# A change to a kernel

A Trainium2 kernel in raw Bass. Each change is traced through the code before it is run; then its result is given, and at the end why.

## The inputs

From the reference program:

~~~python
kernel_name = 'mk_perceiver_d1_seqx_r2_b2b66c'
~~~

The reference program's inputs, by name, type and shape:

~~~text
x: float32 [1, 256, 512]
ctx_1024: float32 [1, 25088, 512]
L0_xattn_Wq: float32 [512, 512]
L0_xattn_Wk: float32 [512, 512]
L0_xattn_Wv: float32 [512, 512]
L0_xattn_Wo: float32 [512, 512]
L0_attn_Wqk: float32 [512, 1024]
L0_attn_bqk: float32 [1024]
L0_attn_Wv: float32 [512, 512]
L0_attn_bv: float32 [512]
L0_attn_Wn: float32 [512, 16]
L0_attn_bn: float32 [16]
L0_attn_Wo: float32 [512, 512]
L0_attn_bo: float32 [512]
L0_ffn_w1_w: float32 [2048, 512]
L0_ffn_w1_s: float32 [2048]
L0_ffn_w2_w: float32 [2048, 512]
L0_ffn_w2_s: float32 [2048]
L0_ffn_h1_w: float32 [2048, 2048]
L0_ffn_h1_s: float32 [2048]
L0_ffn_h2_w: float32 [2048, 2048]
L0_ffn_h2_s: float32 [2048]
L0_ffn_w3_w: float32 [512, 2048]
L0_ffn_w3_s: float32 [512]
~~~

## The kernel

This version passes the check below. Parts that the changes do not touch are left out, as marked.

~~~python
from contextlib import ExitStack
import numpy as np
import concourse.bass as bass
from concourse import mybir
F32 = mybir.dt.float32
F32R = mybir.dt.float32r
I32 = mybir.dt.int32
BF16 = mybir.dt.bfloat16
ALU = mybir.AluOpType
ACT = mybir.ActivationFunctionType
P = 128
L = 256
E = 512
S = 25088
H = 16
D = E // H
# ... lines 17 to 20 left out
HG = P // D
# ... lines 22 to 26 left out
HS = CH // 2
# ... lines 28 to 30 left out
def f32(ap):
    return ap.bitcast(F32)
class Chain:
    def __init__(self, engine, sem):
        self.engine, self.sem, self.n = engine, sem, 0
# ... lines 36 to 40 left out
        self.engine.wait_ge(self.sem, n)
class Layernorm:
    def __init__(self, nc, dve, x, xn, stats, mv, chain, var_ready, sd_ready, done, xn_ready):
        self.nc, self.dve, self.x, self.xn, self.stats, self.mv = nc, dve, x, xn, stats, mv
        self.chain, self.var_ready, self.sd_ready, self.done, self.xn_ready = chain, var_ready, sd_ready, done, xn_ready
    def moments(self, a):
        nc, mv = self.nc, self.mv
        self.chain.wait(self.chain.add(nc.vector.bn_stats(self.stats[:, a, :], self.x[:, a, :])))
        self.chain.wait(self.chain.add(nc.vector.bn_aggr(mv[:, a, 0:2], self.stats[:, a, :])))
        nc.vector.tensor_scalar_add(mv[:, a, 2:3], mv[:, a, 1:2], EPS).then_inc(self.var_ready, 1)
    def normalised(self, a):
        nc, mv = self.nc, self.mv
        self.dve.wait_ge(self.sd_ready, self.done + a + 1)
        self.chain.wait(self.chain.add(nc.vector.reciprocal(mv[:, a, 3:4], mv[:, a, 2:3])))
        nc.vector.tensor_scalar(self.xn[:, a, :], self.x[:, a, :], mv[:, a, 0:1], mv[:, a, 3:4],
                                ALU.subtract, ALU.mult).then_inc(self.xn_ready, 1)
def roots(nc, act, mv, var_ready, sd_ready, done):
    for a in range(LT):
        act.wait_ge(var_ready, done + a + 1)
        nc.scalar.activation(mv[:, a, 2:3], mv[:, a, 2:3], ACT.Sqrt).then_inc(sd_ready, 1)
def table(nc, keep, function):
    one = keep["one"]
    keep["tables"] += 1
    nc.scalar.activation(one[:, keep["tables"]:keep["tables"] + 1], one[:, 0:1], function)
def keep_clock(nc, keep, to, n):
    zeros = keep["zeros"]
    for _ in range(n):
        nc.tensor.matmul(to, zeros[:, 0:P], zeros[:], start=True, stop=True, skip_group_check=True)
def cross_attention(nc, x, ctxT, wqT, wkT, wvT, woT, wqk, wv, bv, wo, w_all, biases, keep):
    ident, x1, qst, next_weights = keep["ident"], keep["x1"], keep["rows"][0], keep["weights"][1]
    with ExitStack() as stack:
        def sb(name, shape, dt=F32):
            return stack.enter_context(nc.sbuf_tensor(name, shape, dt))
        def sem(name):
            return stack.enter_context(nc.semaphore(name))
        first_w = keep["weights"][0][:, :, :, :].rearrange("p a k n -> p (a k n)").rearrange(
            "p (i k h n) -> p i k h n", i=8, k=2, h=2)
        def gap(name, floats):
            sb(name, [P, floats])
        gap("before_x_combos", 64)
        xc = sb("x_combos", [P, 7, 2, 2, HS], F32R)
        gap("before_more_weights", 16)
        more_w = sb("more_weights", [P, 7, 2, 2, HE], F32R)
        wk, wv_c = [first_w[:, i] for i in range(7)], [more_w[:, i] for i in range(7)]
        raw, tmp = sb("ctx_raw", [P, KE, CH]), sb("x_sum", [P, 2, HS])
        gap("before_k_stack", 48)
        kst, kst_f32 = keep["two_types"](stack, "k_stack", [P, 2, 2, HG, 2, HS])
        parts_r, parts = keep["two_types"](stack, "parts", [P, 4, 2, HS])
        kc, vt = parts[:, 0:3], parts[:, 3]
        kr_hi, kr_lo = sb("k_rows_hi", [P, 2, 2, HS], F32R), sb("k_rows_lo", [P, 2, 2, HS], F32R)
        v_r, v = keep["two_types"](stack, "v", [P, 2, TC, E])
        probs = sb("probs", [P, RING_U, HG * L])
        stats, mv = sb("ln_stats", [P, LT, 6]), sb("ln_mv", [P, LT, 4])
        zeros = keep["zeros"]
        piece, bias, bits = next_weights[:, 3, 2:4, :].bitcast(I32), tmp[:].rearrange("p k n -> p (k n)"), keep["bits"]
        oT, wo_sb = v[:, 0, 0:2, :].rearrange("p a n -> p (a n)").rearrange("p (g l) -> p g l", g=G), raw
        def as_rows(ap):
            return ap.rearrange("p a b -> p (a b)").rearrange("p (k n) -> p k n", k=KE)
        wk_raw, wv_raw = as_rows(probs[:, 0:2, :]), as_rows(probs[:, 2:4, :])
        wq_raw = as_rows(probs[:, 6:8, :])
        x_sb = probs[:, 4, :].rearrange("p (a n) -> p a n", a=LT)
        xn = probs[:, 5, :].rearrange("p (a n) -> p a n", a=LT)
        spare = kst_f32[:, 1, :, :, :, :].rearrange("p i j r n -> p (i j r n)")
        wk_sum = spare[:, 0:2048].rearrange("p (i k n) -> p i k n", i=4, k=2)
        xnT = spare[:, 2048:3072].rearrange("p (k l) -> p k l", k=KE)
        wv_sum = probs[:, 4:6, :].rearrange("p a b -> p (a b)").rearrange("p (i k n) -> p i k n", i=4, k=2)
        qr_hi, qr_lo = (parts_r[:, 2 * b:2 * b + 2, :, :].rearrange("p a r n -> p (a r n)") for b in range(2))
        def as_groups(rows):
            return f32(rows).rearrange("p (g l) -> p g l", g=G)
        w21 = v_r[:, 1, :, :].rearrange("p a n -> p (a n)").rearrange("p (w k b n) -> p w k b n", w=2, k=2, b=2)
        sc = [stack.enter_context(nc.psum_tensor(f"sc{i}", [P, HG * L], F32)) for i in range(2)]
        kp = stack.enter_context(nc.psum_tensor("kp", [P, CH], F32))
        vp = stack.enter_context(nc.psum_tensor("vp", [P, E], F32))
        acc = stack.enter_context(nc.psum_tensor("acc", [P, G, L], F32))
        k2, v2 = (p[:].rearrange("p (r n) -> p r n", r=2) for p in (kp, vp))
        k0 = (k2, sc[0][:, 0:CH].rearrange("p (r n) -> p r n", r=2), k2, k2)
        x_loaded, wq_loaded, wo_loaded = sem("x_loaded"), sem("wq_loaded"), sem("wox_loaded")
        wv_loaded, ctx_loaded = sem("wv_loaded"), sem("ctx_loaded")
        wk_loaded, ctx0_loaded = [sem(f"wk_loaded{i}") for i in range(2)], [sem(f"ctx0_loaded{i}") for i in range(2)]
        ident_zero, const_ready, chain = sem("ident_zero"), sem("const_ready"), sem("dve_chain")
# ... lines 121 to 126 stand in the diff
        wk_summed, wv_summed = sem("wk_summed"), sem("wv_summed")
        wk_hi, wv_hi, wk_ready, wv_ready = sem("wk_hi"), sem("wv_hi"), sem("wk_ready"), sem("wv_ready")
        x_step, x_hi, x_ready = sem("x_step"), sem("x_hi"), sem("x_ready")
        k_made, kt_saved, k11_hi, k11_lo = sem("k_made"), sem("kt_saved"), sem("k11_hi"), sem("k11_lo")
        k_sum, k_hi, k_lo = sem("k_sum"), sem("k_hi"), sem("k_lo")
        hi_moved, lo_moved = [sem(f"hi_moved{q}") for q in range(4)], [sem(f"lo_moved{q}") for q in range(4)]
        hi_twice = [sem(f"hi_twice{q}") for q in range(4)]
        x0_hi, x0_ready = sem("x0_hi"), sem("x0_ready")
        k0_made, v0_made, v0_saved = sem("k0_made"), sem("v0_made"), sem("v0_saved")
        v_made, vt_saved, v11_saved, v_sum = sem("v_made"), sem("vt_saved"), sem("v11_saved"), sem("v_sum")
        scores_ready, probs_ready, probs_used = sem("scores_ready"), sem("probs_ready"), sem("probs_used")
        piece_loaded = [sem(f"piece_loaded{i}") for i in range(2)]
        piece_used = sem("piece_used")
        o_saved, o_projected, x1_ready = sem("o_saved"), sem("o_projected"), sem("x1_ready")
        block = stack.enter_context(nc.Block())
        x_rows = x[0].rearrange("(a p) n -> p a n", p=P)
        SCALE = float(D) ** -0.5
        MOVED = HG * 16
        def quarter(w, i, j):
            return w[:, 2 * j:2 * j + 2, HE * i:HE * (i + 1)]
        FIRST_W, COMBOS = ((0, 0), (0, 1), (1, 0), (1, 1)), (6, 3, 4, 7)
        def w_part(w, w_of, lower_left, s, n):
            if n <= 4:
                i, j = FIRST_W[n - 1]
                return quarter(w, i, j), (w_of[0], w_of[1], w21[:, lower_left], w_of[4])[n - 1]
            return s[:, n - 5], w_of[COMBOS[n - 5] - 1]
        X0 = ((0, 0, 1), (1, 0, 2), (0, 1, 6), (1, 1, 7))
        def x0_part(n):
            k, j, slot = X0[n - 1]
            return quarter(raw, j, k), xc[:, slot - 1]
        def x_source(r, i):
            b11, b12, b21, b22 = (quarter(r, j, k) for k in range(2) for j in range(2))
            return (b11, b21, tmp[:], b12, tmp[:], b11, b22)[i - 1]
        QUADRANT = ((0, 0), (1, 0), (1, 1), (0, 1))
        def v_at(par, q):
            i, j = QUADRANT[q]
            return v[:, par, 2 * j:2 * j + 2, HE * i:HE * (i + 1)]
        BY_HALF = [(t, g) for half, groups in enumerate(((0, 1, 2, 3), (2, 3, 0, 1))) for pair in (groups[:2], groups[2:])
                   for t in (2 * half, 2 * half + 1) for g in pair]
        GROUPS_DONE = (2, 3, 0, 1)
        N = TC * G
        PLACE = (4, 5, 2, 3, 6, 7, 8, 0, 1)
        def unit_of(par, n):
            return n + N * (1 - par)
        def place(par, n):
            return PLACE[unit_of(par, n) % RING_U]
        def weighed_of(par, n):
            u = unit_of(par, n)
            before = u - RING_U if u >= RING_U else max(w for w in range(2 * N) if w % RING_U == u) - 2 * N
            return before + 1 - N * (1 - par)
        SUMS = {3: ("t", 3), 4: ("t", 2), 5: ("t", 1), 6: (2, 2), 7: (3, 3)}
        K_PART = {"t": 0, 1: 0, 2: 2, 3: 1}
        LOOPED = (NC - 5) // 2 * 2
        assert LOOPED == UNITS and UNIT == TC * PIECE
        def chunks(engine, one):
            def flags(c):
                return c == 0, c + 1 < NC, c + 2 < NC, False
            one(0, 0, *flags(0))
            with engine.Fori(0, LOOPED // 2) as i:
                one(i * 2 + 1, 1, False, True, True, True)
                one(i * 2 + 2, 0, False, True, True, True)
            for c in range(LOOPED + 1, NC):
                one(c, c % 2, *flags(c))
        @block.sync
        def _(sp):
            for half in range(2):
                at = slice(2 * half, 2 * half + 2)
                sp.dma_start(wk_raw[:, at, :], wkT[:, at, :]).then_inc(wk_loaded[half], 16)
                sp.dma_start(raw[:, at, :], ctxT[0][:, at, :]).then_inc(ctx0_loaded[half], 16)
            sp.wait_ge(wk_loaded[0], 16)
            sp.dma_start(wv_raw, wvT).then_inc(wv_loaded, 16)
            sp.wait_ge(ctx0_loaded[0], 16)
            sp.dma_start(x_sb, x_rows).then_inc(x_loaded, 16)
            sp.wait_ge(wk_loaded[1], 16)
            sp.dma_start(wq_raw, wqT).then_inc(wq_loaded, 16)
            def stack_rows(m, q, free=False):
                i, half = QUADRANT[q]
                to, at = f32(kst[:, half, i, :, :, :]), q % 2
                if q == 0:
                    sp.wait_ge(k11_hi, m + 1)
                else:
                    sp.wait_ge(k_hi, m * 3 + q)
                for j in range(HG):
                    sp.dma_start(to[0:D, j, :, :], f32(kr_hi[D * j:D * (j + 1), at, :, :])).then_inc(hi_moved[q], 16)
                if q == 0:
                    sp.wait_ge(k11_lo, m + 1)
                else:
                    sp.wait_ge(k_lo, m * 3 + q)
                for j in range(HG):
                    sp.dma_start(to[D:2 * D, j, :, :], f32(kr_lo[D * j:D * (j + 1), at, :, :])).then_inc(lo_moved[q], 16)
                if q == 2 and free:
                    sp.wait_ge(scores_ready, m * (TC * G))
                sp.wait_ge(hi_moved[q], m * MOVED + MOVED)
                sp.dma_start(to[2 * D:3 * D], to[0:D]).then_inc(hi_twice[q], 16)
            def stack_queries():
                to = f32(qst[:, :, :, :])
                sp.wait_ge(q_hi, 1)
                for j in range(HG):
                    sp.dma_start(to[0:D, j, :, :], as_groups(qr_hi)[D * j:D * (j + 1)]).then_inc(q_stacked, 16)
                sp.wait_ge(q_lo, 1)
                for j in range(2):
                    sp.dma_start(to[2 * D:3 * D, j, :, :], as_groups(qr_lo)[D * j:D * (j + 1)]).then_inc(q_stacked, 16)
            stack_rows(0, 0)
            stack_rows(0, 1)
            sp.wait_ge(x0_ready, 4)
            sp.dma_start(raw[:], ctxT[1]).then_inc(ctx_loaded, 16)
            stack_queries()
            sp.wait_ge(wk_ready, 8)
            for q in range(2, 4):
                stack_rows(0, q)
            sp.dma_start(x1[:], x_rows).then_inc(x_loaded, 16)
            wn, bqk, bn = biases
            sp.dma_start(keep["wn"][:], wn).then_inc(keep["bias_loaded"], 16)
            sp.dma_start(keep["bqk"][:], bqk).then_inc(keep["bias_loaded"], 16)
            sp.dma_start(keep["bn"][:], bn).then_inc(keep["bias_loaded"], 16)
            def one(c, par, first, k_next, split_next, looped):
                m = c + 1
                if k_next:
                    for q in range(4):
                        stack_rows(m, q, True)
            chunks(sp, one)
            sp.wait_ge(x_ready, 7 * (NC - 1))
            sp.dma_start(wo_sb[:], woT).then_inc(wo_loaded, 16)
            sp.wait_ge(k_made, (NC - 1) * 7)
            sp.dma_start(next_weights[:, 0, :, :], wv).then_inc(keep["wv_loaded"], 16)
            sp.dma_start(next_weights[:, 1, :, :], wqk[:, :, 0:E]).then_inc(keep["wqk_loaded"], 16)
            sp.dma_start(next_weights[:, 2, :, :], wqk[:, :, E:2 * E]).then_inc(keep["wqk_loaded"], 16)
            sp.dma_start(next_weights[:, 3, :, :], wo).then_inc(keep["wo_loaded"], 16)
            sp.dma_start(bias, bv.partition_broadcast(P)).then_inc(bv_loaded, 16)
        @block.gpsimd
        def _(pool):
            nc.gpsimd.memset(keep["one"][:, 0:1], 1.0).then_inc(one_ready, 1)
            nc.gpsimd.memset(zeros[:], 0.0).then_inc(zeros_ready, 1)
            nc.gpsimd.memset(bits[:], 0).then_inc(piece_used, 1)
            nc.gpsimd.memset(ident[:], 0.0).then_inc(ident_zero, 1)
# ... lines 262 to 267 stand in the diff
            table(nc, keep, ACT.Sqrt)
            def queries_from(a):
                act.wait_ge(xnT_made, a + 1)
                nc.scalar.activation(xnT[:, :, a * P:(a + 1) * P], sc[1][:, a * E:(a + 1) * E].rearrange(
                    "p (k l) -> p k l", k=KE), ACT.Copy).then_inc(xnT_ready, 1)
            def sigmoid(c, par, n, at, first):
                t, g = at
                act.wait_ge(scores_ready, c * (TC * G) + (n + 1))
                if not first:
                    act.wait_ge(probs_used, c * N + weighed_of(par, n))
                elif n >= RING_U:
                    act.wait_ge(probs_used, weighed_of(par, n))
                elif t == 0:
                    act.wait_ge(wv_ready if g >= 2 else wk_ready, 8)
                nc.scalar.activation(probs[:, place(par, n), :], sc[g % 2][:], ACT.Sigmoid).then_inc(probs_ready, 1)
            def k_part(m):
                act.wait_ge(k_made, (m - 1) * 7 + 1)
                nc.scalar.activation(kc[:, 0, :, :], k2, ACT.Copy).then_inc(kt_saved, 1)
            def v_part(m):
                act.wait_ge(v_made, (m - 1) * 7 + 1)
                nc.scalar.activation(vt[:], v2, ACT.Copy).then_inc(vt_saved, 1)
            def k_first(m, first=False):
                act.wait_ge(k_made, (m - 1) * 7 + 2)
                if not first:
                    act.wait_ge(hi_moved[2], m * MOVED)
                nc.scalar.activation(kr_hi[:, 0, :, :], k2, ACT.Copy).then_inc(k11_hi, 1)
            def v_first(m, par):
                act.wait_ge(v_made, (m - 1) * 7 + 2)
                nc.scalar.activation(v_at(par, 0), v2, ACT.Copy).then_inc(v11_saved, 1)
            def wk_round(n):
                if n <= 4:
                    act.wait_ge(wk_loaded[FIRST_W[n - 1][1]], 16)
                else:
                    act.wait_ge(wk_summed, n - 4)
                source, to = w_part(wk_raw, wk, 0, wk_sum, n)
                nc.scalar.activation(to[:, :, 0, :], source, ACT.Copy).then_inc(wk_hi, 1)
            def wv_round(n):
                act.wait_ge(wv_loaded, 16)
                if n > 4:
                    act.wait_ge(wv_summed, n - 4)
                source, to = w_part(wv_raw, wv_c, 1, wv_sum, n)
                nc.scalar.activation(to[:, :, 0, :], source, ACT.Copy).then_inc(wv_hi, 1)
            def x0_round(n):
                act.wait_ge(ctx0_loaded[X0[n - 1][0]], 16)
                source, to = x0_part(n)
                nc.scalar.activation(to[:, :, 0, :], source, ACT.Copy).then_inc(x0_hi, 1)
            def k0_part(q):
                act.wait_ge(k0_made, q + 1)
                if q >= 2:
                    act.wait_ge(hi_moved[q - 2], MOVED)
                nc.scalar.activation(kr_hi[:, q % 2, :, :], k0[q], ACT.Copy).then_inc(k_hi if q else k11_hi, 1)
            def v0_part(q):
                act.wait_ge(v0_made, q + 1)
                nc.scalar.activation(v_at(0, q), v2, ACT.Copy).then_inc(v0_saved, 1)
            wk_round(1)
            x0_round(1)
            wk_round(2)
            x0_round(2)
            wk_round(3)
            wk_round(4)
            wv_round(1)
            wv_round(2)
            wv_round(3)
            k0_part(0)
            wv_round(4)
            roots(nc, act, mv, var_ready, sd_ready, 0)
            x0_round(3)
            x0_round(4)
            k0_part(1)
            v0_part(0)
            for a in range(LT):
                queries_from(a)
            table(nc, keep, ACT.Sigmoid)
            v0_part(1)
            for n in range(5, 9):
                wk_round(n)
            for n in range(5, 9):
                wv_round(n)
            act.wait_ge(q_made, 1)
            nc.scalar.activation(qr_hi, sc[0][:], ACT.Copy, scale=SCALE).then_inc(q_hi, 1)
            to = f32(qst[:, :, :, :])
            act.wait_ge(q_hi, 1)
            for j in range(HG):
                nc.scalar.dma_start(to[D:2 * D, j, :, :], as_groups(qr_hi)[D * j:D * (j + 1)]).then_inc(q_stacked, 16)
            k0_part(2)
            act.wait_ge(q_lo, 1)
            for j in range(2, HG):
                nc.scalar.dma_start(to[2 * D:3 * D, j, :, :], as_groups(qr_lo)[D * j:D * (j + 1)]).then_inc(q_stacked, 16)
# ... lines 356 to 390 left out
        def _(dve):
# ... lines 392 to 422 left out
            def wk_rest(n):
                dve.wait_ge(wk_hi, n)
                source, to = w_part(wk_raw, wk, 0, wk_sum, n)
                nc.vector.tensor_tensor(to[:, :, 1, :], source, f32(to[:, :, 0, :]), ALU.subtract).then_inc(wk_ready, 1)
# ... lines 427 to 570 left out
            for a, projected in enumerate((kp, vp)):
                dve.wait_ge(o_projected, a + 1)
                nc.vector.tensor_tensor(x1[:, a, :], x1[:, a, :], projected[:], ALU.add).then_inc(x1_ready, 1)
                dve.wait_ge(x1_ready, a + 1)
                norm.moments(a)
                norm.normalised(a)
                transposed(a)
            dve.wait_ge(bv_loaded, 16)
            for a, made in enumerate((kp, vp)):
                dve.wait_ge(v1_made, a + 1)
                nc.vector.tensor_tensor(keep["v"][:, a, :], made[:], bias, ALU.add).then_inc(v1_ready, 1)
            dve.wait_ge(v1_ready, LT)
        @block.tensor
        def _(pe):
            pe.wait_ge(zeros_ready, 1)
            keep_clock(nc, keep, kp[:], 11)
            for b in range(G * L // 512):
                nc.tensor.matmul(acc[:, 2 * b:2 * b + 2, :], zeros[:, 0:P], zeros[:], start=True, stop=True,
                                 skip_group_check=True)
            def transposed(a):
                pe.wait_ge(xn_ready, a + 1)
                for k in range(KE):
                    last = nc.tensor.transpose(sc[1][:, a * E + k * P:a * E + (k + 1) * P],
                                               xn[:, a, k * P:(k + 1) * P], ident[:])
                last.then_inc(xnT_made, 1)
            TERMS = ((0, 0), (1, 0), (0, 1))
            FRESH = (1, 3, 6)
            def k_product(m, i, first=False, rows=(0, 1)):
                if rows[0] == 1:
                    pass
                elif i == 1 and first:
                    pe.wait_ge(k_lo, 3)
                elif i == 1:
                    pe.wait_ge(k_sum, (m - 1) * 5)
                elif i == 2:
                    pe.wait_ge(kt_saved, m)
                elif i == 3:
                    pe.wait_ge(k11_lo, m + 1)
                elif i > 3:
                    pe.wait_ge(k_sum, (m - 1) * 5 + (i - 3))
                for r in rows:
                    n = 0
                    for a, b in TERMS:
                        for k in range(2):
                            last = nc.tensor.matmul(k2[:, r, :], wk[i - 1][:, k, a, r * P:(r + 1) * P],
                                                    xc[:, i - 1, k, b, :], start=i in FRESH and r == 0 and n == 0,
                                                    stop=r == 1 and n == 5, skip_group_check=True)
                            n += 1
                if rows[-1] == 1:
                    last.then_inc(k_made, 1)
            def v_product(m, i, first=False, rows=(0, 1)):
                if rows[0] == 1:
                    pass
                elif i == 1 and first:
                    pe.wait_ge(v0_saved, 4)
                elif i == 1:
                    pe.wait_ge(v_sum, (m - 1) * 5)
                elif i == 2:
                    pe.wait_ge(vt_saved, m)
                elif i == 3:
                    pe.wait_ge(v11_saved, m)
                elif i > 3:
                    pe.wait_ge(v_sum, (m - 1) * 5 + (i - 3))
                for r in rows:
                    n = 0
                    for a, b in TERMS:
                        for k in range(2):
                            last = nc.tensor.matmul(v2[:, r, :], xc[:, i - 1, k, b, r * P:(r + 1) * P],
                                                    wv_c[i - 1][:, k, a, :], start=i in FRESH and r == 0 and n == 0,
                                                    stop=r == 1 and n == 5, skip_group_check=True)
                            n += 1
                if rows[-1] == 1:
                    last.then_inc(v_made, 1)
            def scores(c, n, order, free):
                t, g = order[n]
                if free:
                    pe.wait_ge(probs_ready, c * (TC * G) + (n - 1))
                if t % 2 == 0 and g % 2 == 0:
                    q = {(0, 0): 0, (0, 2): 1, (2, 2): 2, (2, 0): 3}[t, g]
                    pe.wait_ge(lo_moved[q], c * MOVED + MOVED)
# ... lines 651 to 658 stand in the diff
                    t, g = order[n]
                    if n not in (units[0], N // 2):
                        pass
                    elif first:
                        pe.wait_ge(v0_saved, 2 if t < 2 else 4)
                    elif t < 2:
                        pe.wait_ge(v11_saved, c)
                        pe.wait_ge(v_sum, (c - 1) * 5 + 3)
                    else:
                        pe.wait_ge(v_sum, (c - 1) * 5 + 5)
                    pe.wait_ge(probs_ready, c * N + (n + 1))
                    for j in range(HG):
                        h = g * HG + j
                        last = nc.tensor.matmul(acc[D * j:D * (j + 1), g, :], v[:, par, t, h * D:(h + 1) * D],
                                                probs[:, place(par, n), j * L:(j + 1) * L], start=False, stop=False,
                                                skip_group_check=True)
                    last.then_inc(probs_used, 1)
            W0 = (wk[0], wk[1], w21[:, 0], wk[4]), (wv_c[0], wv_c[1], w21[:, 1], wv_c[4])
            X0_OF = {0: (xc[:, X0[0][2] - 1], xc[:, X0[1][2] - 1]), 1: (xc[:, X0[2][2] - 1], xc[:, X0[3][2] - 1])}
            def k_block(q):
                i, half = QUADRANT[q]
                pe.wait_ge(x0_ready, 1 if q == 0 else 2 * half + 2)
                pe.wait_ge(wk_ready, 1 if q == 0 else 2 * i + 2)
                if q == 2:
                    pe.wait_ge(k11_lo, 1)
                elif q == 3:
                    pe.wait_ge(k_lo, 2)
                n = 0
                for h in range(2):
                    if q == 0 and h == 1:
                        keep_clock(nc, keep, sc[0][:, 0:CH], 4)
                        pe.wait_ge(wk_ready, 2)
                        pe.wait_ge(x0_ready, 2)
                    w, x = W0[0][2 * i + h], X0_OF[half][h]
                    for r in range(2):
                        for a, b in TERMS:
                            for k in range(2):
                                last = nc.tensor.matmul(k0[q][:, r, :], w[:, k, a, r * P:(r + 1) * P], x[:, k, b, :],
                                                        start=n == 0, stop=n == 23, skip_group_check=True)
                                n += 1
                last.then_inc(k0_made, 1)
            def v_block(q):
                i, half = QUADRANT[q]
                pe.wait_ge(wv_ready, 2 * i + 2)
                if q:
                    pe.wait_ge(v0_saved, q)
                n = 0
                for h in range(2):
                    w, x = W0[1][2 * i + h], X0_OF[half][h]
                    for r in range(2):
                        for a, b in TERMS:
                            for k in range(2):
                                last = nc.tensor.matmul(v2[:, r, :], x[:, k, b, r * P:(r + 1) * P], w[:, k, a, :],
                                                        start=n == 0, stop=n == 23, skip_group_check=True)
                                n += 1
                last.then_inc(v0_made, 1)
            k_block(0)
            k_block(1)
            v_block(0)
            pe.wait_ge(const_ready, 1)
            for a in range(LT):
                transposed(a)
            v_block(1)
            pe.wait_ge(wq_loaded, 16)
            pe.wait_ge(xnT_ready, LT)
            pe.wait_ge(k_lo, 1)
            for g in range(G):
                for k in range(KE):
                    last = nc.tensor.matmul(sc[0][:, g * L:(g + 1) * L], wq_raw[:, k, g * P:(g + 1) * P],
                                            xnT[:, k, :], start=k == 0, stop=k == KE - 1)
            last.then_inc(q_made, 1)
            for q in range(2, 4):
                k_block(q)
                v_block(q)
# ... lines 733 to 738 stand in the diff
                def unit(n):
                    scores(c, n, order, not (first and n < 2))
                def pair(p):
                    unit(2 * p)
                    unit(2 * p + 1)
                def keys(i, rows=(0, 1)):
                    if rows[0] == 0:
                        pe.wait_ge(x_ready, c * 7 + i)
                    k_product(m, i, first, rows)
                def values(i, rows=(0, 1)):
                    v_product(m, i, first, rows)
                def keys_around(i, scored, n):
                    keys(i, (0,))
                    scored(n)
                    keys(i, (1,))
                def last_pair(p):
                    scores(m, 2 * p, order, True)
                    scores(m, 2 * p + 1, order, True)
                def ahead_of_last():
                    pair(0)
                    keys(1)
                    pair(1)
                    keys(2)
                    values(1)
                    pair(2)
                    keys(3)
                    pair(3)
                    keys(4)
                    weigh(c, par, range(8), order)
                    for p in range(4, 7):
                        pair(p)
                        keys(p + 1)
                    pair(7)
                    values(2)
                    last_pair(0)
                    weigh(c, par, range(8, N), order)
                    for p in range(1, 5):
                        values(p + 2)
                        last_pair(p)
                    values(7)
                def last():
                    weigh(c, par, range(2), order)
                    pair(5)
                    weigh(c, par, range(2, 6), order)
                    pair(6)
                    weigh(c, par, range(6, 10), order)
                    pair(7)
                    weigh(c, par, range(10, N), order)
                def alone():
                    pair(0)
                    keys(1)
                    values(1)
                    pair(1)
                    keys(2)
                    values(2)
                    pair(2)
                    keys(3)
                    values(3)
                    pair(3)
                    keys(4)
                    values(4)
                    weigh(c, par, range(8), order, first)
                    pair(4)
                    keys(5)
                    values(5)
                    pair(5)
                    keys(6)
                    values(6)
                    pair(6)
                    keys(7)
                    pair(7)
                    values(7)
                    weigh(c, par, range(8, N), order, first)
                def odd():
                    keys_around(1, pair, 0)
                    values(1)
                    pair(1)
                    keys(2)
                    values(2)
                    pair(2)
# ... lines 819 to 897 left out
def self_attention(nc, scales, s3, bo, w_all, keep):
# ... lines 899 to 902 left out
    with ExitStack() as stack:
        def sb(name, shape, dt=F32):
            return stack.enter_context(nc.sbuf_tensor(name, shape, dt))
        def sem(name):
            return stack.enter_context(nc.semaphore(name))
# ... lines 908 to 928 left out
        mask_one, heads_one, heads_step, const_ready = (
# ... lines 930 to 949 left out
        def _(pool):
# ... lines 951 to 954 left out
            nc.gpsimd.affine_select(out=heads[:], in_=heads[:], compare_op=ALU.is_ge, fill=0.0, base=0,
                                    pattern=[[P, G], [1, P]], channel_multiplier=-D).then_inc(heads_step, 1)
            pool.wait_ge(heads_step, 1)
            nc.gpsimd.affine_select(out=heads[:], in_=heads[:], compare_op=ALU.is_ge, fill=0.0, base=D - 1,
                                    pattern=[[-P, G], [-1, P]], channel_multiplier=D).then_inc(const_ready, 1)
            pool.wait_ge(mask_one, 1)
            for at in (0, L):
                nc.gpsimd.affine_select(out=mask[:, at:at + P], in_=mask[:, at:at + P], compare_op=ALU.is_ge,
                                        fill=0.0, base=0, pattern=[[1, P]],
                                        channel_multiplier=-1).then_inc(const_ready, 1)
# ... lines 965 to 984 left out
        def _(dve):
# ... lines 986 to 1010 left out
            dve.wait_ge(const_ready, 3)
# ... lines 1012 to 1047 left out
        def _(pe):
# ... lines 1049 to 1058 left out
            def scores(g):
# ... lines 1060 to 1065 left out
                for j in range(HG):
                    rows = slice(D * j, D * (j + 1))
# ... lines 1068 to 1071 left out
            def weigh(g):
# ... lines 1073 to 1075 left out
                for s in range(LT):
                    for j in range(HG):
                        h = g * HG + j
                        last = nc.tensor.matmul(cx_p[D * j:D * (j + 1), g, s * P:L], v[:, s, h * D:(h + 1) * D],
# ... lines 1080 to 1088 left out
            pe.wait_ge(const_ready, 1)
# ... lines 1090 to 1151 left out
def mlp(nc, w_all, out, keep):
    x2, raw, raw_loaded = keep["x2"], keep["raw"], keep["raw_loaded"]
    w_hi, w_lo, w_rounded, w_split = keep["w_hi"], keep["w_lo"], keep["w_rounded"], keep["w_split"]
    with ExitStack() as stack:
        def sb(name, shape, dt=F32):
            return stack.enter_context(nc.sbuf_tensor(name, shape, dt))
        def sem(name):
            return stack.enter_context(nc.semaphore(name))
# ... lines 1160 to 1167 left out
        py = [stack.enter_context(nc.psum_tensor(f"py{i}", [P, E], F32)) for i in range(LT)]
# ... lines 1169 to 1321 left out
def build(nc, x, ctxT, wqT, wkT, wvT, woT, wqk, bqk, wv, bv, wn, bn, wo, bo,
          w_all, s1, s2, sh1, sh2, s3, out):
    with ExitStack() as stack:
        def sb(name, shape, dt=F32):
            return stack.enter_context(nc.sbuf_tensor(name, shape, dt))
        def sem(name):
            return stack.enter_context(nc.semaphore(name))
# ... lines 1329 to 1391 left out
~~~

## The check

Each version is built for the chip and then run in the instruction-level simulator with its race detector on. The run must end, and the outputs must be finite and agree with the reference within bounds. A version can fail by a data race, a semaphore race, a deadlock, NaN or inf, wrong values, a read of memory that it has not written, or a refusal by the build. The simulator fills memory that was never written with NaN and refuses most reads of bytes that still belong to an earlier tile.

## Change 1, to the kernel above

~~~diff
--- before.py
+++ after.py
@@ -121,6 +121,7 @@
         var_ready, sd_ready, xn_ready = sem("var_ready"), sem("sd_ready"), sem("xn_ready")
         xnT_made, xnT_ready, q_made = sem("xnT_made"), sem("xnT_ready"), sem("q_made")
         one_ready, zeros_ready = sem("one_ready"), sem("zeros_ready")
+        q_rows_zero, k_rows_zero = sem("q_rows_zero"), [sem(f"k_rows_zero{i}") for i in range(2)]
         xn1_ready, xn1T_made, xn1T_ready = sem("xn1_ready"), sem("xn1T_made"), sem("xn1T_ready")
         bv_loaded, v1_made, v1_ready = sem("bv_loaded"), sem("v1_made"), sem("v1_ready")
         q_hi, q_lo, q_stacked = sem("q_hi"), sem("q_lo"), sem("q_stacked")
@@ -262,6 +263,14 @@
             pool.wait_ge(ident_zero, 1)
             nc.gpsimd.affine_select(out=ident[:], in_=ident[:], compare_op=ALU.not_equal, fill=1.0,
                                     base=0, pattern=[[-1, P]], channel_multiplier=1).then_inc(const_ready, 1)
+            pool.wait_ge(const_ready, 1)
+            nc.gpsimd.memset(f32(qst[3 * D:P, :, :, :]), 0.0).then_inc(q_rows_zero, 1)
+            pool.wait_ge(q_rows_zero, 1)
+            nc.gpsimd.memset(kst_f32[3 * D:P, 0, :, :, :, :], 0.0).then_inc(k_rows_zero[0], 1)
+            pool.wait_ge(wk_ready, 8)
+            pool.wait_ge(q_made, 1)
+            pool.wait_ge(k_rows_zero[0], 1)
+            nc.gpsimd.memset(kst_f32[3 * D:P, 1, :, :, :, :], 0.0).then_inc(k_rows_zero[1], 1)
         @block.scalar
         def _(act):
             act.wait_ge(one_ready, 1)
@@ -651,8 +660,8 @@
                     pe.wait_ge(hi_twice[q], c * 16 + 16)
                 for j in range(HG):
                     last = nc.tensor.matmul(sc[g % 2][:, j * L:(j + 1) * L],
-                                            kst[0:3 * D, t // 2, g // 2, j, g % 2, t % 2 * P:(t % 2 + 1) * P],
-                                            qst[0:3 * D, j, g, :], start=True, stop=True)
+                                            kst[:, t // 2, g // 2, j, g % 2, t % 2 * P:(t % 2 + 1) * P],
+                                            qst[:, j, g, :], start=True, stop=True)
                 last.then_inc(scores_ready, 1)
             def weigh(c, par, units, order, first=False):
                 for n in units:
@@ -733,6 +742,9 @@
             for ready in (wk_ready, wv_ready):
                 pe.wait_ge(ready, 8)
             pe.wait_ge(q_stacked, 3 * MOVED)
+            pe.wait_ge(q_rows_zero, 1)
+            for zero in k_rows_zero:
+                pe.wait_ge(zero, 1)
             def one(c, par, first, k_next, split_next, looped):
                 m = c + 1
                 order = BY_HALF
~~~

### Trace

1. The diff, hunk by hunk.
- Hunk 1 adds the semaphores `q_rows_zero`, `k_rows_zero[0]` and `k_rows_zero[1]`.
- Hunk 2 adds three GpSimd memsets: `f32(qst[3 * D:P, ...])`, `kst_f32[3 * D:P, 0, ...]` and `kst_f32[3 * D:P, 1, ...]`. It waits on `const_ready`, `q_rows_zero`, `wk_ready`, `q_made` and `k_rows_zero[0]`.
- Hunk 3 widens the score matmul operands `kst` and `qst` from partitions 0:96 to 0:128. The output `sc[g % 2]` is unchanged.
- Hunk 4 makes TensorE wait on the three new semaphores before the chunk loop.

2. Shapes. D = 512 // 16 = 32, HG = 4, so `3 * D:P` is partitions 96 to 127, one whole quadrant. `kp` is `[P, CH]` and `k2` splits it as r=2 with rows HS; `raw` is `[P, KE, CH]` and shares a layout with `woT`, so CH = 512 and HS = 256. One half of `kst` holds 2·4·2·256 = 4096 floats per partition. `spare` is half 1: `wk_sum` takes floats 0:2048 and `xnT` 2048:3072, on all 128 partitions. Both memsets on `kst_f32` go to SBUF from GpSimd, which is allowed; no PSUM operand is involved.

3. Do other writers touch partitions 96 to 127? `stack_rows` writes `to[0:D]`, `to[D:2 * D]` and `to[2 * D:3 * D]`. `stack_queries` and the ScalarE DMAs write the same three ranges of `qst`. The DMAs and the memsets therefore cover disjoint partitions, and once zeroed the rows stay zero through all chunks.

4. Half 0 of `kst`. No alias of `kst_f32[:, 0]` appears in the printed code. Its top quadrant is written only by the second memset, which increments `k_rows_zero[0]`. TensorE waits for it with `pe.wait_ge(zero, 1)` before any `scores` call. That read is ordered.

5. Half 1: could the third memset clobber `wk_sum` or `xnT` while they are in use?
- `wk_sum` is read by ScalarE in `wk_round(n)` for n = 5..8, then by VectorE in `wk_rest(n)` after `dve.wait_ge(wk_hi, n)`, each incrementing `wk_ready`. The value 8 is the final count that the SyncE and TensorE streams also use. At 8, all eight `wk_rest` instructions have completed, each after its `wk_round`, and each late `wk_round` after `act.wait_ge(wk_summed, n - 4)`, which covers the writes of `wk_sum`. `pool.wait_ge(wk_ready, 8)` closes this.
- `xnT` is written in `queries_from(a)` (increments `xnT_ready`) and read by the query matmuls after `pe.wait_ge(xnT_ready, LT)`. `last.then_inc(q_made, 1)` sits on the last matmul. The Trainium skill (TensorE page) states that matmuls start and end in program order, so `q_made` = 1 covers all of them. `pool.wait_ge(q_made, 1)` closes this one.
- Floats 3072:4096 have no user before the memset.

6. Can the new waits form a cycle? The memset needs `wk_ready` = 8 and `q_made` = 1. TensorE increments `q_made` before the `k_block(2)`, `k_block(3)` calls, and it already waits for `wk_ready` 8 just ahead of the new waits. Neither count depends on anything GpSimd issues after the new lines: `one_ready`, `zeros_ready`, `piece_used`, `ident_zero` and `const_ready` are all incremented earlier in its stream. The third memset is the last instruction of the GpSimd block, since `@block.scalar` follows. No cycle exists.

7. Semaphore counts. Each new semaphore gets one increment of 1 and is waited at 1, so no wait can be met by a different increment. In `cross_attention` the only printed increment of `const_ready` is the `affine_select`; the one in `self_attention` is a separate semaphore. `pool.wait_ge(const_ready, 1)` is a second waiter at the final value. The new TensorE waits stand outside `Fori` and run once. Three more semaphores is small against the 256 on the core, of which some are reserved; the total cannot be formed because lines are left out.

8. GpSimd neighbours. The Trainium skill (GPSIMD Engine Reference) warns that consecutive Pool instructions are not a barrier between cores. Here every new memset follows a wait on the previous Pool instruction: `const_ready`, `q_rows_zero`, then `k_rows_zero[0]`. They also write different bytes and read nothing.

9. `qst` is `keep["rows"][0]`, allocated in lines that are left out. The printed code has no use of it before the DMAs of `stack_queries`. Later phases begin after this block, and the memset has completed before TensorE's first score matmul through `q_rows_zero`. Its partition count is not printed; `keep["rows"]` is indexed `[0:D]` to `[2 * D:3 * D]` only, and the change addresses `3 * D:P`.

10. The arithmetic. Before: the contraction over 96 rows gives k_hi·q_hi + k_lo·q_hi + k_hi·q_lo. After: rows 96 to 127 add 0·0 on both operands. Both sides are zeroed, so no NaN times zero arises. First trip, c = 0, (t, g) = (0, 0): reads `kst[:, 0, 0, j, 0, 0:128]` and `qst[:, j, 0, :]`, top rows zero by steps 4 and 9. For t = 2 it reads half 1, zero by step 5. A middle chunk and the last chunk read the same top rows, which step 3 shows untouched. `start=True, stop=True`, M = 128 and N = 256 are unchanged, so the banks and written-bits behave as before. K = 128 from partition 0 is the full array.

11. Operand types. The matmul reads `kst` as float32r. The memsets write through `kst_f32`, the float32 name from `two_types`, and through `f32(qst...)`. Does reading under one name what was written under the other count as unwritten? The printed code writes `v` in `v_at` and `w21` through `v_r` over the same bytes, but each is read under its own name. For `kst`, the DMAs write `f32(kst[...])`, the name that the matmul reads. The new zero rows are the first printed case of bytes written under `kst_f32` and read under `kst`. `two_types` is left out. By its use it gives two views of one set of bytes, which the memset does fill. For `qst` the write is a bitcast of the same tensor. A compute-engine write typed float32 that feeds a float32r matmul differs from the other producers here, which write `F32R` tiles directly (`kr_hi`, `xc`). Whether the build rejects that, the Trainium skill does not say. The value 0.0 is exact in both types.

12. Forecast. Every new write is ordered against earlier users and later readers, the counts are unambiguous, and the added product is zero. The riskiest new access is the memset over `wk_sum` and `xnT`, closed by `pool.wait_ge(wk_ready, 8)` and `pool.wait_ge(q_made, 1)`, with the read closed by `pe.wait_ge(zero, 1)`. The open points are the float32 write read as float32r, the two names of `k_stack` and the unprinted shape of `qst`; no printed line shows a failure there. The version is expected to pass.

Verdict before the run: it passes the check (chance of passing: 57 in 100).

### Result

The version read memory that it had not written, or went out of bounds.

~~~text
RuntimeError: Attempt to read data for sbuf tensor k_stack_r (id: 25) accessed memory that's potentially conflicting with
  - k_stack (line 1344, 
~~~

## Trying a fix

Step 11 raised this fault as an open point: the two new `kst_f32` memsets write under `k_stack`, the score matmul reads `k_stack_r` (id 25), and the message, cut after `line 1344,`, reports that clash. The repair must write both zero halves through `f32(kst[...])`, the name that the stacking DMAs use.

~~~diff
--- before.py
+++ after.py
@@ -267,9 +267,9 @@
             nc.gpsimd.memset(f32(qst[3 * D:P, :, :, :]), 0.0).then_inc(q_rows_zero, 1)
             pool.wait_ge(q_rows_zero, 1)
-            nc.gpsimd.memset(kst_f32[3 * D:P, 0, :, :, :, :], 0.0).then_inc(k_rows_zero[0], 1)
+            nc.gpsimd.memset(f32(kst[3 * D:P, 0, :, :, :, :]), 0.0).then_inc(k_rows_zero[0], 1)
             pool.wait_ge(wk_ready, 8)
             pool.wait_ge(q_made, 1)
             pool.wait_ge(k_rows_zero[0], 1)
-            nc.gpsimd.memset(kst_f32[3 * D:P, 1, :, :, :, :], 0.0).then_inc(k_rows_zero[1], 1)
+            nc.gpsimd.memset(f32(kst[3 * D:P, 1, :, :, :, :]), 0.0).then_inc(k_rows_zero[1], 1)
         @block.scalar
         def _(act):
~~~

All 128 partitions of `kst` are then last written under the name that the score matmul reads. In half 1 the memset also takes over rows that `wk_sum` and `xnT` held, after `wk_ready` reaches 8 and `q_made` reaches 1. No count or space total changes. The build accepted the same bitcast memset for `qst`. The remaining risk is a user of these rows in the left-out lines, or a fault hidden so far, so a pass is likely. Chance of passing: 88 in 100.

The patched version passed the check.

The run confirms that zeroing through `f32(kst[...])` meets the check (the patched version was not run on a chip). The patch changes only the tensor name that owns the bytes: addresses, values and waits are those of the failing version, so it quiets the check while the program does the same. That the addresses are the same rests on `two_types`, which is left out; the use of its two results as one buffer supports it. The patch gives up no part of the change. No run tested the half 1 hunk alone.

## Why change 1 failed

The rule comes from the check's statement and the message: most reads are refused where the bytes belong to another tensor. A bitcast keeps the tensor; the twin name does not.

The kernel before the change also wrote through `kst_f32`, in `wk_sum` and `xnT`. It was protected because the score matmul read only `kst[0:3 * D, ...]`, and `stack_rows` rewrote those rows through `f32(kst[:, half, i, :, :, :])` first. As both names stand for the same memory and `pe.wait_ge(zero, 1)` orders the read, only the checker objects (chip not run).

The trace in hindsight. Step 11 reached the place: "The new zero rows are the first printed case of bytes written under `kst_f32` and read under `kst`." It then set against the doubt that the memset does fill the "two views of one set of bytes", which does not answer whose bytes they are. The printed code pointed the other way: `stack_rows` uses `f32(kst[...])` although `kst_f32` is at hand, and the same hunk uses `f32(qst[...])`. The check's statement on bytes that belong to another tile completed the case.

Step 4's "No alias of `kst_f32[:, 0]`" missed that `kst` itself is the alias. Step 12 listed the two names as open but ranked the ordering higher. Its "no printed line shows a failure there" was false: the memset lines and the widened `kst[:, ...]` read, taken with the check's statement, show it.

The float32 write feeding a float32r matmul, doubted in step 11, remains in the patched version and was not refused.

To carry over. When a change widens a read over a buffer that has two tensor names for the same bytes, and the check assigns bytes to tensors, see that the last writer of each newly read range uses the tensor that the reader uses; a bitcast of that tensor counts, the twin name does not.
